# A change to a kernel

A Trainium2 kernel in raw Bass. Each change is traced through the code before it is run; then its result is given, and at the end why.

## The inputs

The reference program's inputs, by name, type and shape:

~~~text
L0_attn_hidden_states: float32 [1, 1024, 256]
L0_attn_Wq: float32 [256, 256]
L0_attn_Wk: float32 [256, 64]
L0_attn_Wv: float32 [256, 64]
L0_attn_Wo: float32 [256, 256]
L0_ffn_gate_w: float32 [60, 256]
L0_ffn_shared_gate_w: float32 [1, 256]
L0_ffn_w13: float32 [60, 352, 256]
L0_ffn_w2: float32 [60, 256, 176]
L0_ffn_se_gate_up_w: float32 [1408, 256]
L0_ffn_se_down_w: float32 [256, 704]
L0_c: float32 [1, 256]
L0_wmod: float32 [256, 1536]
~~~

## The kernel

This version passes the check below. Parts that the changes do not touch are left out, as marked.

~~~python
import concourse.bass as bass
from concourse import mybir
from contextlib import ExitStack
def adaln_layer(nc, x_in, cos_in, sin_in, c_in, wmod_in, wqkv_in, wo_in, wr_in, segu_in, sedn_in,
                w13_in, w2_in, w2any_in, h2rows, ychoice, out):
    f32, bf16, i32, u32 = mybir.dt.float32, mybir.dt.bfloat16, mybir.dt.int32, mybir.dt.uint32
    ALU, ACT, AX = mybir.AluOpType, mybir.ActivationFunctionType, mybir.AxisListType
    S, D = x_in.shape
    P = 128
    NT, NC = S // P, D // P
    HD, NH, NG = 16, 16, 4
    HP = 32
    AR = 4 * HD
    BM = 2 * HD
    BR = BM + 2
    NP = NH // 2
    QKV = (NH + 2 * NG) * HD
    NE, TOPK = 60, 4
    W1 = w13_in.shape[2]
    I13 = (W1 - D) // NC
    I = I13 // 2
    OWN = 112
    SHARED = I - OWN
    ISH = segu_in.shape[1] // 2
    SHH = ISH // 2
    NSC = (ISH + P - 1) // P
    SLAST = ISH - (NSC - 1) * P
    MAXOV = (S * TOPK) // P - 1
    EPS = 1e-5
    RING = 10
    LAPS = NE // RING
    BUFS = RING
    XBUFS = 2 * RING
    U = 2 * NG
    LEAD = NT + 2
    STEPS = U * NT
    Q_FILL, O_FILL = [4 * NT + 3], []
# ... lines 38 to 48 left out
    EARLY = NT - 2
    WARM = 14
    AT_BANK, WO_BANK, H2_BANK = (4, 5, 1, 2), (7, 4, 4, 5), (5, 7, 7, 4)
    NB = NE + MAXOV
    POOL_TILES = (2, 3, 5)
    ctx = ExitStack()
    with ctx:
        def sb(name, shape, dt=f32):
            return ctx.enter_context(nc.sbuf_tensor(name, shape, dt))
        def ps(name, shape):
            return ctx.enter_context(nc.psum_tensor(name, shape, f32))
        def sem(name):
            return ctx.enter_context(nc.semaphore(name))
# ... lines 62 to 65 left out
        QS = sb("QS", [P, 3 * 4 * 512 * 2], bf16)
        QT = sb("QT", [P, NP, S], bf16)
        QSB = sb("QSB", [P, NT, NH, AR], bf16)
        QTB = sb("QTB", [P, 2, 2, 512], bf16)
        KT = sb("KT", [P, NG, S], bf16)
        negm = sb("negm", [P, 2, 4, 4])
        SC = sb("SC", [P, 2048])
        VA = sb("VA", [P, NT, NG, HP])
        QSA = QS[:, 0:NT * NH * AR].rearrange("p (t h c) -> p t h c", t=NT, h=NH)
        QSf = QS[:, :].bitcast(f32)
        PT = [QSf[:, 2048 * b:2048 * b + 2048].rearrange("p (j q) -> p j q", j=4) for b in range(3)]
        OT = sb("OT", [P, 512])
        MOD = sb("MOD", [P, 2, D])
        modc = sb("modc", [P, 6, NC])
# ... lines 80 to 117 left out
        KSA = SC[:, :].bitcast(bf16).rearrange("p (t g c) -> p t g c", t=NT, g=NG)
        KSB = QS[:, NT * NH * AR:].rearrange("p (t g c) -> p t g c", t=NT, g=NG)
# ... lines 120 to 131 left out
        AT = qkv[:, :, :].rearrange("p t n -> p (t n)")[:, 0:NT * D].rearrange("p (t n) -> p t n", t=NT)
        KTB = xh[:, :, :].rearrange("p t n -> p (t n)").bitcast(bf16).rearrange("p (g s) -> p g s", g=NG)
        QSBf = QSB[:, :, :, :].rearrange("p t h c -> p (t h c)").bitcast(f32)
        SH = QTf[:, 0:NT * D].rearrange("p (t n) -> p t n", t=NT)
        OH = QTf[:, 2048:2048 + NT * TOPK * NE].rearrange("p (t k e) -> p t k e", t=NT, k=TOPK)
        PR = QSBf[:, 0:NT * TOPK * NE].rearrange("p (t k e) -> p t k e", t=NT, k=TOPK)
# ... lines 138 to 144 left out
        def carve(rows, width, n):
            at[0] += width * n
            return [QSf[0:rows, at[0] - width * (n - b):at[0] - width * (n - b) + width] for b in range(n)]
        qkvf, xhf = (v[:, :, :].rearrange("p t n -> p (t n)") for v in (qkv, xh))
        XG = carve(P, D, RING) + [qkvf[:, D * b:D * b + D] for b in range(XBUFS - RING)]
        XGT = carve(P, D, 2)
        YS = carve(P, D, 4) + [xhf[:, D * b:D * b + D] for b in range(BUFS - 4)]
        HS, HST = carve(P, 2 * I, 2), carve(P, 3 * P, 2)
        SL = [OT[:, I * b:I * b + I] for b in range(2)]
# ... lines 154 to 158 left out
        YG = [ringf[:, TOPK * D * t:TOPK * D * (t + 1)].rearrange("p (k n) -> p k n", k=TOPK) for t in range(NT)]
        EP = [ps(f"EP{p}", [P, 2, 512]) for p in range(2)]
        M2 = ps("M2", [P, 2, 512])
        PV = ps("PV", [P, 512])
        M3 = ps("M3", [P, 512])
        BANK = [EP[0][:, 0], EP[0][:, 1], EP[1][:, 0], EP[1][:, 1], M2[:, 0], M2[:, 1], PV[:, :], M3[:, :]]
        MR = [BANK[4], BANK[5], BANK[7]]
# ... lines 166 to 184 left out
        m_xt, m_xtev, m_gu, m_silu, m_h, m_ht, m_htev, m_y, m_yev = (sem(f"m_{n}") for n in ("xt", "xtev", "gu", "silu", "h", "ht", "htev", "y", "yev"))
# ... lines 186 to 189 left out
        def q_unit(n):
            return n % NG, n // NG
        QK = [(0, "K", 0, 0), (0, "Q", 0, 0), (0, "Q", 0, 2), (0, "K", 0, 2), (0, "Q", 0, 4), (0, "Q", 0, 6),
              (1, "K", 0, 0), (1, "K", 0, 2), (0, "K", 1, 0), (0, "K", 1, 2), (1, "K", 1, 0), (1, "K", 1, 2),
              (1, "Q", 0, 0), (1, "Q", 0, 2), (1, "Q", 0, 4), (1, "Q", 0, 6)]
        QK_COUNT, MOD_AT = (6, 6, 8, 8, 10, 12, 12, 16, 16, 16), (1, 8)
        def max_part(k):
            u, i = divmod(k, NT)
            return u, i % 4, i // 4
        tt1 = slice(NT // 2, NT)
        q1 = qkv[:, tt1, 0:NH * HD].rearrange("p t (h d) -> p t h d", d=HD)
        def q_part(h, i):
            return QSA[:, 4 * h:4 * h + 4, :, HD * i:HD * i + HD]
        def k_parts(buf, h, i, n):
            return buf[:, 4 * h:4 * h + 4, :, HD * i:HD * (i + n)]
        def residual(h, n):
            return qkv[:, 4 * h:4 * h + 4, n * HD:(NH if n == 0 else NH + NG) * HD].rearrange("p t (h d) -> p t h d", d=HD)
        def rope_parts(h, lo=0, hi=NH + NG):
            tt = slice(4 * h, 4 * h + 4)
            pr = qkv[:, tt, 0:(NH + NG) * HD].rearrange("p t (h i two) -> p t h i two", h=NH + NG, two=2)[:, :, lo:hi]
            cs = [w[:, tt, :].unsqueeze(2).to_broadcast([P, 4, hi - lo, 4]) for w in (cosr, sinr)]
            R = [rt[h][:, k].rearrange("p t (h i) -> p t h i", i=4)[:, :, lo:hi] for k in range(4)]
            return pr[:, :, :, 0:4, 0], pr[:, :, :, 0:4, 1], cs, R
        def qk_evac(item, bank):
            h, kind, part, j = item
            dst = QT if kind == "Q" else (KT, KTB)[part]
            return (dst[:, j:j + 2, 512 * h:512 * h + 512],
                    bank.bitcast(bf16).rearrange("p (j s) -> p j s", j=2))
        @block.sync
        def _(sp):
# ... lines 220 to 236 left out
            def load_pair(e, k):
                sp.dma_start(w13[:, k:k + 2, :], w13_in[bass.ds(e, 2), :, :].rearrange("e p n -> p e n")).then_inc(ld_w[k // 2], 16)
                sp.dma_start(w2[:, k // 2, :], w2_in[bass.ds(e * SHARED, 2 * SHARED), :]).then_inc(ld_w[k // 2], 16)
# ... lines 240 to 244 left out
            def expert(e, k):
                if k % 2 == 0:
                    sp.wait_ge(m_y, e - 2)
                    load_pair(e + 6, (k + 6) % RING)
            def overflow_weights(b, done):
                x = sp.value_load(ovei[0:1, bass.ds(b, 1)], min_val=0, max_val=NE - 1)
                sp.dma_start(w13[:, 0, 0:W1 - D], w13_in[bass.ds(x, 1), :, 0:W1 - D].rearrange("e p n -> p (e n)")).then_inc(done, 16)
                sp.dma_start(w13[0:OWN, 0, W1 - D:W1], w2any_in[bass.ds(x * I, OWN), :]).then_inc(done, 16)
                sp.dma_start(w2[0:SHARED, 0, :], w2any_in[bass.ds(x * I + OWN, SHARED), :]).then_inc(done, 16)
# ... lines 254 to 268 left out
            for b in range(1, BUFS):
                sp.wait_ge(y_st[b], 16 * (NE // BUFS))
            sp.wait_ge(y_st[0], nov * 16 + 16 * (NE // BUFS))
            for t in range(NT):
                sp.dma_start(YG[t], ychoice[TOPK * P * t:TOPK * P * (t + 1), :].rearrange("(p k) n -> p k n", k=TOPK)).then_inc(s_yg[t], 16)
# ... lines 274 to 282 left out
        def _(pool):
# ... lines 284 to 300 left out
            def parts_of_k_in_B(h):
                pool.wait_ge(s_ks, 1)
                pool.wait_ge(s_k1, 5 * h)
                for i in range(2):
                    pool.tensor_copy(k_parts(KSB, h, 4 * i + 1, 1), k_parts(KSA, h, 0, 1))
                    ins = pool.tensor_tensor(k_parts(KSB, h, 4 * i, 1), residual(h, NH), k_parts(KSA, h, 1, 1), ALU.subtract)
                ins.then_inc(s_kb, 1)
            def parts_of_q_in_B(h):
                tt = slice(4 * h, 4 * h + 4)
                pool.tensor_copy(QSB[:, tt, :, 0:HD], q_part(h, 0))
                pool.tensor_tensor(QSB[:, tt, :, HD:BM], residual(h, 0), q_part(h, 2), ALU.subtract).then_inc(s_qb, 1)
            def minus_max(u):
                g, qh = q_unit(u)
                part = QSB[:, 4 * qh:4 * qh + 4, 4 * g:4 * g + 4, :]
                pool.wait_ge(s_neg, u + 1)
                pool.tensor_copy(part[:, :, :, BM], negm[:, u % 2]).then_inc(s_negh, 1)
                pool.wait_ge(s_negh, u + 1)
                pool.tensor_tensor(part[:, :, :, BM + 1], negm[:, u % 2], part[:, :, :, BM], ALU.subtract).then_inc(s_negm, 1)
            def divide(u):
                g, qh = q_unit(u)
                o = OT[:, :].rearrange("p (t j c) -> p t j c", t=4, j=4)
                pool.wait_ge(s_minus1, 1)
                pool.wait_ge(a_free, 2 * u + 3)
                if u < U - 2:
                    pool.tensor_tensor(rsum[:, u % 2], o[:, :, :, HD], minus1[:, 0:16].rearrange("p (t j) -> p t j", t=4), ALU.pow).then_inc(s_rsum, 1)
                pool.wait_ge(s_rsum, u + 1)
                pool.tensor_tensor(AT[:, 4 * qh:4 * qh + 4, 4 * HD * g:4 * HD * (g + 1)].rearrange("p t (j d) -> p t j d", j=4),
                                   o[:, :, :, 0:HD], rsum[:, u % 2].unsqueeze(3).to_broadcast([P, 4, 4, HD]), ALU.mult).then_inc(s_div, 1)
# ... lines 329 to 331 left out
            def then(ins):
                turned[0] += 1
                ins.then_inc(s_turn, 1)
                pool.wait_ge(s_turn, turned[0])
            def turn_half_1(lo, hi):
                a, b, cs, R = rope_parts(1, lo, hi)
                pool.tensor_tensor(R[0], a, cs[0], ALU.mult)
                pool.tensor_tensor(R[1], b, cs[1], ALU.mult)
                pool.tensor_tensor(R[2], a, cs[1], ALU.mult)
                then(pool.tensor_tensor(R[3], b, cs[0], ALU.mult))
                pool.tensor_tensor(a, R[0], R[1], ALU.subtract)
                return pool.tensor_tensor(b, R[2], R[3], ALU.add)
# ... lines 344 to 381 left out
            pool.wait_ge(s_iota, 5)
            pool.tensor_copy(apart[:, :], numbers[:, 0:NB + BUFS - 1]).then_inc(s_iota, 1)
            for u in range(U - 1):
                minus_max(u + 1)
# ... lines 386 to 394 left out
            def rows_of(e, b, done):
                pool.indirect_dma_start(out=XG[b], out_offset=None, in_=h2rows,
                                        in_offset=bass.IndirectOffsetOnAxis(ap=tab[:, 0, e:e + 1], axis=0),
                                        bounds_check=S - 1, oob_is_err=False).then_inc(done, 16)
            def send(e, b):
                pool.indirect_dma_start(out=ychoice, out_offset=bass.IndirectOffsetOnAxis(ap=tab[:, 1, e:e + 1], axis=0),
                                        in_=YS[b], in_offset=None, bounds_check=S * TOPK - 1, oob_is_err=False).then_inc(y_st[b], 16)
            pool.wait_ge(h2_st, 32)
            pool.wait_ge(s_tab, 2)
# ... lines 404 to 409 left out
            for e in range(NE + 1):
                if ahead <= NE and ahead < XBUFS + 4 * e // 5:
                    pool.wait_ge(m_xt, ahead - XBUFS + 1)
                    rows_of(ahead, ahead % XBUFS, xg_ld[ahead % XBUFS])
                    ahead += 1
# ... lines 415 to 418 left out
            with pool.If(nov > 1):
                with pool.Fori(1, nov) as i:
                    n = MAXOV - 1
                    late, spare = tab[:, :, NE:NB], small[:, 0:2 * n].bitcast(u32).rearrange("p (k b) -> p k b", k=2)
                    nil = zero[:, 0:1].unsqueeze(2).to_broadcast([P, 2, n])
                    pool.wait_ge(y_st[0], i * 16 + 16 * (NE // BUFS))
                    pool.tensor_tensor(spare, late[:, :, 1:n + 1], nil, ALU.add).then_inc(m_next, 1)
                    pool.wait_ge(m_next, i * 2 - 1)
# ... lines 427 to 443 left out
        def _(act):
            act.wait_ge(ld_c, 16)
            nc.scalar.activation(ccol[:, 1, :], ccol[:, 0, :], ACT.Exp, scale=-1.0).then_inc(s_ec, 1)
            def modulated(dst, bank, tp, k):
                for c in range(NC):
                    ins = nc.scalar.activation(dst[:, c, 256 * tp:256 * tp + 256].rearrange("p (t n) -> p t n", t=2),
                                               bank.rearrange("p (t c n) -> p t c n", t=2, c=NC)[:, :, c, :], ACT.Identity,
                                               scale=modc[:, k + 1, c:c + 1], bias=modc[:, k, c:c + 1])
                return ins
            act.wait_ge(s_modc, 1)
            def rows_T1(tp):
                act.wait_ge(s_tr, tp + 1)
                modulated(hT, BANK[3 + tp], tp, 0).then_inc(s_trev, 1)
            def q_copy(h, i, o):
                return nc.scalar.activation(q_part(h, i), q_part(h, o), ACT.Copy)
# ... lines 459 to 472 left out
            def qk(n):
                act.wait_ge(s_qk, n + 1)
                dst, src = qk_evac(QK[n], BANK[n % 4])
                nc.scalar.activation(dst, src, ACT.Copy).then_inc(s_qkA, 1)
            def later_mod(b):
                act.wait_ge(s_mod, b + 2)
                if b == 0:
                    ins = nc.scalar.activation(MOD[:, :, :], BANK[6].rearrange("p (b n) -> p b n", b=2), ACT.Copy)
                else:
                    ins = nc.scalar.activation(modc[:, 3:5, :], BANK[6][:, 2 * NC:4 * NC].rearrange("p (k c) -> p k c", k=2), ACT.Copy)
                ins.then_inc(s_modev, 1)
            for n in range(1, 6):
# ... lines 485 to 500 left out
            def take_B(u):
                act.wait_ge(m_fill, Q_FILL[u])
                src = MR[(Q_FILL[u] - 1) % 3].bitcast(bf16).rearrange("p (j s) -> p j s", j=2)
                nc.scalar.activation(QTB[0:AR + BR, u % 2], src[0:AR + BR], ACT.Copy).then_inc(a_free, 1)
            def take_output(u):
                act.wait_ge(m_fill, O_FILL[u])
                nc.scalar.activation(OT[:, :], MR[(O_FILL[u] - 1) % 3], ACT.Copy).then_inc(a_free, 1)
            def take_sums(u):
                act.wait_ge(pv_step, NT * (u + 1))
                if u:
                    act.wait_ge(s_div, u)
                nc.scalar.activation(OT[:, :], PV[:, :], ACT.Copy).then_inc(s_atev, 1)
            def attention_T(tp):
                act.wait_ge(s_at, tp + 1)
                for c in range(NC):
                    ins = nc.scalar.activation(hT[:, c, 256 * tp:256 * tp + 256].rearrange("p (t n) -> p t n", t=2),
                                               BANK[AT_BANK[tp]].rearrange("p (t c n) -> p t c n", t=2, c=NC)[:, :, c, :], ACT.Copy)
                ins.then_inc(s_trev, 1)
            def rows_T2(tp):
                act.wait_ge(s_tr2, tp + 1)
                modulated(h2T, BANK[H2_BANK[tp]], tp, 3).then_inc(s_tr2ev, 1)
            def router_exp(h):
                act.wait_ge(s_ld, h + 1)
                tt = slice(4 * h, 4 * h + 4)
                nc.scalar.activation(probs[:, tt, :], probs[:, tt, :], ACT.Exp).then_inc(s_pe, 1)
            take_B(0)
            later_mod(1)
            for n in range(STEPS):
# ... lines 529 to 533 left out
                for p in range(2):
                    act.wait_ge(e_fill, 2 * n + p + 1)
                    if n >= 3 and p == 0:
                        act.wait_ge(pv_step, n - 2)
                    nc.scalar.activation(PT[n % 3][:, 2 * p:2 * p + 2, :], EP[p][:, :, :], ACT.Exp, scale=HD ** -0.5).then_inc(e_done, 1)
                if s == 0 and u:
                    take_sums(u - 1)
# ... lines 541 to 553 left out
            router_exp(1)
            nc.scalar.activation(sgate[:, 0, :], sgate[:, 1, :], ACT.Exp, scale=-1.0).then_inc(s_pe, 1)
            def shared_evac(t):
                act.wait_ge(s_shtr, t + 1)
                if t:
                    act.wait_ge(s_dn, t)
                nc.scalar.activation(shT[:, 0:4, :], BANK[4].rearrange("p (c n) -> p c n", c=4), ACT.Copy)
                nc.scalar.activation(shT[:, 4, :], BANK[5][:, 0:P], ACT.Copy)
                nc.scalar.activation(shT[0:SLAST, 5, :], BANK[5][0:SLAST, P:2 * P], ACT.Copy).then_inc(s_shT, 1)
            def shared_silu(t):
                act.wait_ge(s_gate, t + 1)
                if t:
                    act.wait_ge(s_shh, t)
                nc.scalar.activation(shg.rearrange("p (a n) -> p a n", a=2), EP[0][:, :, 0:SHH], ACT.Silu).then_inc(s_silu, 1)
            act.wait_ge(s_raw, 1)
            nc.scalar.activation(shg, shg, ACT.Silu).then_inc(s_silu, 1)
            shared_silu(1)
            shared_evac(0)
            for t in range(2, EARLY):
                shared_silu(t)
                shared_evac(t - 1)
                if t < 4:
                    ch = slice(16 * (t - 2), 16 * (t - 2) + 16)
                    act.wait_ge(s_iota, 4)
                    act.wait_ge(s_eq, t - 1)
                    nc.scalar.activation(values[:, ch, 1, :], by_block[:, ch, :], ACT.Copy, scale=one_up[:, 0:1]).then_inc(s_lo, 1)
            shared_evac(EARLY - 1)
            def silu(e, b, first=False):
                act.wait_ge(m_gu, e + 1)
                if not first:
                    act.wait_ge(m_h, e - 1)
                nc.scalar.activation(SL[b], BANK[b][:, 0:I], ACT.Silu).then_inc(m_silu, 1)
            for k in range(RING):
                silu(k, k % 2, first=k < 2)
            with act.Fori(1, LAPS - 1) as o:
                for k in range(RING):
                    silu(o * RING + k, k % 2)
            for e in range(NE - RING, NE + 1):
                silu(e, e % 2)
            act.wait_ge(s_over, 1)
            nov = act.value_load(novi[0:1, 0:1], min_val=1, max_val=MAXOV)
            with act.If(nov > 1):
                with act.Fori(1, nov) as i:
                    act.wait_ge(m_gu, i + (NE + 1))
                    act.wait_ge(m_h, i + NE)
                    nc.scalar.activation(SL[0], BANK[0][:, 0:I], ACT.Silu).then_inc(m_silu, 1)
            def weighted(t):
                act.wait_ge(s_yg[t], 16)
                for k in range(TOPK):
                    nc.scalar.activation(YG[t][:, k, :], YG[t][:, k, :], ACT.Copy, scale=top[:, t, k:k + 1]).then_inc(s_weighted, 1)
            shared_silu(NT - 2)
            shared_silu(NT - 1)
            shared_evac(NT - 2)
            weighted(POOL_TILES[0])
            weighted(POOL_TILES[1])
            shared_evac(NT - 1)
            weighted(POOL_TILES[2])
        @block.vector
        def _(dve):
            count = [0]
            def then(ins):
                count[0] += 1
                ins.then_inc(dv, 1)
                dve.wait_ge(dv, count[0])
            def statistics(h, var_sem):
                for t in range(4 * h, 4 * h + 4):
                    ins = nc.vector.bn_stats(stats[:, t, :], x[:, t, :])
                then(ins)
                for t in range(4 * h, 4 * h + 4):
                    ins = nc.vector.bn_aggr(mv[:, t, :], stats[:, t, :])
                then(ins)
                nc.vector.tensor_scalar(veps[:, 4 * h:4 * h + 4], mv[:, 4 * h:4 * h + 4, 1], EPS, None, ALU.add).then_inc(var_sem, 1)
            def normalise(h, done):
                for t in range(4 * h, 4 * h + 4):
                    ins = nc.vector.tensor_scalar(xh[:, t, 0:D], x[:, t, :], mv[:, t, 0:1], rstd[:, t:t + 1], ALU.subtract, ALU.mult)
                ins.then_inc(done, 1)
# ... lines 630 to 632 left out
            dve.wait_ge(s_ec, 1)
            then(nc.vector.tensor_scalar(ccol[:, 2, :], ccol[:, 1, :], 1.0, None, ALU.add))
            then(nc.vector.reciprocal(ccol[:, 2, :], ccol[:, 2, :]))
            then(nc.vector.tensor_tensor(ccol[:, 3, :], ccol[:, 0, :], ccol[:, 2, :], ALU.mult))
            dve.wait_ge(s_const, 1)
            for c in range(NC):
                ins = nc.vector.tensor_scalar(crep[:, c, :], ones[:, :], ccol[:, 3, c:c + 1], None, ALU.mult)
            ins.then_inc(s_crep, 1)
            for h in range(2):
# ... lines 642 to 645 left out
                if h == 0:
                    dve.wait_ge(s_mod, 1)
                    nc.vector.tensor_copy(modc[:, 0, :], BANK[0][:, 0:NC])
                    nc.vector.tensor_scalar(modc[:, 1, :], BANK[0][:, NC:2 * NC], 1.0, None, ALU.add).then_inc(s_modc, 1)
            dve.wait_ge(ld_rope, 32)
            dve.wait_ge(s_qkvev, 4)
# ... lines 652 to 677 left out
            def take():
                ring[0] += 1
                taken[0] += 1
                dve.wait_ge(m_fill, ring[0])
                return MR[(ring[0] - 1) % 3]
            def row_max(k, heads):
                u, q, c = max_part(k)
                if k % NT == 0 and u >= 2:
                    dve.wait_ge(s_neg, u - 1)
                for j in heads:
                    src = take()
                    nc.vector.tensor_reduce(out=mx[:, u % 2, q, j, c:c + 1], in_=src, axis=AX.X, op=ALU.max).then_inc(m_free, 1)
                if k % NT == NT - 1 and heads[0] == 0:
                    minus_max(u)
            def minus_max(u):
                dve.wait_ge(m_free, 4 * NT * (u + 1))
                if u >= 2:
                    dve.wait_ge(s_negm, u - 1)
                nc.vector.tensor_reduce(out=negm[:, u % 2], in_=mx[:, u % 2], axis=AX.X, op=ALU.max, negate=True).then_inc(s_neg, 1)
            def take_output():
                g, qh = q_unit(U - 1)
                take()
                o = BANK[0].rearrange("p (t j c) -> p t j c", t=4, j=4)
                then(nc.vector.reciprocal(rsum[:, 0], o[:, :, :, HD]))
                nc.vector.tensor_tensor(AT[:, 4 * qh:4 * qh + 4, 4 * HD * g:4 * HD * (g + 1)].rearrange("p t (j d) -> p t j d", j=4),
                                        o[:, :, :, 0:HD], rsum[:, 0].unsqueeze(3).to_broadcast([P, 4, 4, HD]), ALU.mult).then_inc(m_free, 1)
# ... lines 704 to 718 left out
            dve.wait_ge(s_modev, 2)
            nc.vector.tensor_scalar(modc[:, 4, :], modc[:, 4, :], 1.0, None, ALU.add).then_inc(s_mod1, 1)
            for k in range(2):
                g0 = gtmp[:, 0, :]
                g1 = gtmp[:, 1, :]
                nc.vector.tensor_scalar(g0, MOD[:, k, :], 0.0, 2.0, ALU.is_ge, ALU.mult)
                then(nc.vector.scalar_tensor_tensor(out=g1, in0=MOD[:, k, :], scalar=-1.0, in1=MOD[:, k, :], op0=ALU.mult, op1=ALU.max))
                then(nc.vector.tensor_scalar(g1, g1, 0.25, None, ALU.max))
                then(nc.vector.scalar_tensor_tensor(out=MOD[:, k, :], in0=g0, scalar=-1.0, in1=g1, op0=ALU.add, op1=ALU.mult))
                if k == 0:
# ... lines 729 to 732 left out
            def second_norm(h):
                for tp in (2 * h, 2 * h + 1):
                    dve.wait_ge(s_ao, tp + 1)
                    nc.vector.tensor_tensor(x[:, 2 * tp:2 * tp + 2, :], x[:, 2 * tp:2 * tp + 2, :],
                                            BANK[WO_BANK[tp]].rearrange("p (t n) -> p t n", t=2), ALU.add).then_inc(s_x1, 1)
                dve.wait_ge(s_x1, 2 * h + 2)
                statistics(h, s_var2)
                if h == 0:
                    take_output()
                dve.wait_ge(s_rstd, h + 3)
                normalise(h, s_h2)
            def shared_mul(t):
                dve.wait_ge(s_silu, t + 1)
                dve.wait_ge(s_up, t + 1)
                if t >= 2:
                    dve.wait_ge(s_shtr, t - 1)
                nc.vector.tensor_tensor(shh[t % 2].rearrange("p (a n) -> p a n", a=2), shg.rearrange("p (a n) -> p a n", a=2),
                                        EP[1][:, :, 0:SHH], ALU.mult).then_inc(s_shh, 1)
            def shared_out(t):
                dve.wait_ge(s_dn, t + 1)
                nc.vector.scalar_tensor_tensor(out=SH[:, t, :], in0=BANK[6 + t % 2][:, 0:D], scalar=sgate[:, 0, t:t + 1],
                                               in1=MOD[:, 1, :], op0=ALU.mult, op1=ALU.mult).then_inc(s_sh, 1)
# ... lines 755 to 757 left out
            def router(h):
                tt = slice(4 * h, 4 * h + 4)
                wide4 = lambda v: v[:, tt].unsqueeze(2).to_broadcast([P, 4, NE])
                dve.wait_ge(s_lg, h + 1)
                then(nc.vector.reduce_max(mxl[:, tt], lg[:, tt, 0:NE], AX.X))
# ... lines 763 to 786 left out
            router(1)
            then(nc.vector.tensor_scalar(sgate[:, 1, :], sgate[:, 0, :], 1.0, None, ALU.add))
            then(nc.vector.reciprocal(sgate[:, 0, :], sgate[:, 1, :]))
            shared_mul(1)
            cnt, nov, inc, off = (sm[:, 64 * (k + 1):64 * (k + 1) + NE] for k in range(4))
            base = sm[:, 4 * P:4 * P + NE]
            thr = sm[:, 400:400 + NT - 1]
            nc.vector.tensor_scalar(thr, iotaf[:, 1:NT], float(P), None, ALU.mult)
            then(nc.vector.tensor_scalar(base, iotaf[:, 0:NE], float(P), None, ALU.mult))
            dve.wait_ge(s_rank, 1)
            rank = BANK[7][:, 0:NT * NE].rearrange("p (t e) -> p t e", t=NT)
# ... lines 798 to 810 left out
            def whole(dst, src, n, done, count):
                then(nc.vector.tensor_scalar(dst, src, 0.5 * (1 - n), 1.0 / n, ALU.add, ALU.mult))
                then(nc.vector.tensor_scalar(dst, dst, float(3 * 2 ** 22), None, ALU.add))
                nc.vector.tensor_scalar(dst, dst, -float(3 * 2 ** 22), None, ALU.add).then_inc(done, 1)
                dve.wait_ge(done, count)
            def choices(h):
                tt, ch = slice(4 * h, 4 * h + 4), slice(16 * h, 16 * h + 16)
                then(nc.vector.tensor_tensor(PR[:, tt], OH[:, tt], slot[:, tt, :].unsqueeze(2).to_broadcast([P, 4, TOPK, NE]), ALU.mult))
                then(nc.vector.reduce_sum(slotk[:, ch], PR[:, tt].rearrange("p t k e -> p (t k) e"), AX.X))
                whole(blk[:, ch], slotk[:, ch], P, s_slot, h + 1)
                then(nc.vector.scalar_tensor_tensor(out=row[:, ch], in0=blk[:, ch], scalar=-float(P), in1=slotk[:, ch], op0=ALU.mult, op1=ALU.add))
                nc.vector.tensor_tensor(by_block[:, ch, :], iotaf[:, 0:NB].unsqueeze(1).to_broadcast([P, 16, NB]),
                                        blk[:, ch].unsqueeze(2).to_broadcast([P, 16, NB]), ALU.is_equal).then_inc(s_eq, 1)
                nc.vector.tensor_tensor(by_row[:, ch, :], iotaf[:, :].unsqueeze(1).to_broadcast([P, 16, P]),
                                        row[:, ch].unsqueeze(2).to_broadcast([P, 16, P]), ALU.is_equal).then_inc(s_one, 1)
            def table():
# ... lines 827 to 830 left out
                dve.wait_ge(s_read, 1)
                nc.vector.tensor_scalar(none, lo, 0.0, None, ALU.is_equal)
                whole(tile, hi, TOPK, s_tab, 1)
                nc.vector.scalar_tensor_tensor(out=k, in0=tile, scalar=-float(TOPK), in1=hi, op0=ALU.mult, op1=ALU.add)
                nc.vector.tensor_tensor(apart[:, 0:NB], apart[:, 0:NB], none, ALU.mult)
                then(nc.vector.scalar_tensor_tensor(out=token, in0=tile, scalar=float(P), in1=lo, op0=ALU.mult, op1=ALU.add))
                then(nc.vector.tensor_scalar(token, token, -1.0, None, ALU.add))
                nc.vector.tensor_tensor(lo, token, apart[:, 0:NB], ALU.add)
                then(nc.vector.scalar_tensor_tensor(out=hi, in0=token, scalar=float(TOPK), in1=apart[:, 0:NB], op0=ALU.mult, op1=ALU.add))
# ... lines 840 to 847 left out
            shared_out(1)
            shared_mul(3)
            shared_out(2)
            table()
            for t in range(4, EARLY):
                shared_mul(t)
                shared_out(t - 1)
            nc.vector.tensor_scalar(novi[0:1, 0:1], inc[0:1, NE - 1:NE], 1.0, None, ALU.max)
            ove = PR.rearrange("p t k e -> p (t k) e")[0:1, 0:MAXOV]
            then(nc.vector.tensor_tensor(ove, inc[0:1, :].unsqueeze(1).to_broadcast([1, MAXOV, NE]),
                                         iotaf[0:1, 0:MAXOV].unsqueeze(2).to_broadcast([1, MAXOV, NE]), ALU.is_le))
            then(nc.vector.reduce_sum(slotk[0:1, 0:MAXOV], ove, AX.X))
            nc.vector.tensor_scalar(ovei[0:1, 0:MAXOV], slotk[0:1, 0:MAXOV], float(NE - 1), None, ALU.min).then_inc(s_over, 1)
            def hidden_T(p1, b, both=True):
                dve.wait_ge(m_ht, p1)
                if both:
                    nc.vector.tensor_copy(HST[b][:, 0:P], BANK[4 + b][:, 0:P])
                    nc.vector.tensor_copy(HST[b][0:OWN, P:3 * P], BANK[4 + b][0:OWN, P:3 * P]).then_inc(m_htev, 1)
                else:
                    nc.vector.tensor_copy(HST[b][0:SHARED, 0:P], BANK[4 + b][0:SHARED, 0:P])
                    nc.vector.tensor_copy(HST[b][0:OWN, P:2 * P], BANK[4 + b][0:OWN, P:2 * P]).then_inc(m_htev, 1)
            def rows_T(e1, b):
                dve.wait_ge(m_xt, e1)
                for c in range(NC):
                    ins = nc.vector.tensor_scalar(XGT[b][:, c * P:(c + 1) * P], BANK[2 + b][:, c * P:(c + 1) * P], modc[:, 4, c:c + 1], modc[:, 3, c:c + 1],
                                                  ALU.mult, ALU.add)
                ins.then_inc(m_xtev, 1)
            def hidden(e1, b, pb):
                dve.wait_ge(m_silu, e1)
                nc.vector.tensor_tensor(HS[pb][:, I * b:I * b + I], SL[b], BANK[b][:, I:2 * I], ALU.mult).then_inc(m_h, 1)
            def result(e, k, sent):
                dve.wait_ge(m_y, e + 1)
                if sent is not None:
                    dve.wait_ge(y_st[k % BUFS], sent)
                nc.vector.tensor_tensor(YS[k % BUFS], BANK[6 + k % 2][:, 0:D], MOD[:, 1, :], ALU.mult).then_inc(m_yev, 1)
            def pair(q, e, k, sent, before=2, first_rows=True):
                b = (k // 2) % 2
                if first_rows:
                    rows_T(e + 2, 1)
                if before >= 1:
                    hidden_T(q, 1 - b)
                hidden(e + 1, 0, b)
                if before >= 2:
                    for i in range(2):
                        result(e - 4 + i, (k - 4 + i) % RING, sent(i))
                rows_T(e + 3, 0)
                hidden(e + 2, 1, b)
            rows_T(1, 0)
            rows_T(2, 1)
            shared_out(EARLY - 1)
            for e in range(0, NE, 2):
                pair(e // 2, e, e, lambda i: 16 * ((e - 4 + i) // BUFS) if e - 4 + i >= BUFS else None, e // 2, e > 0)
            hidden_T(NE // 2, 1)
            hidden(NE + 1, 0, 0)
            for e in (NE - 4, NE - 3):
                result(e, e, 16 * (e // BUFS))
            hidden_T(NE // 2 + 1, 0, both=False)
            for e in (NE - 2, NE - 1, NE):
                result(e, e, 16 * (e // BUFS))
            dve.wait_ge(s_over, 1)
            nov_r = dve.value_load(novi[0:1, 0:1], min_val=1, max_val=MAXOV)
            with dve.If(nov_r > 1):
                with dve.Fori(1, nov_r) as i:
                    rows_T(i + (NE + 1), 0)
                    hidden(i + (NE + 1), 0, 0)
                    hidden_T(i + (NE // 2 + 1), 0, both=False)
                    result(i + NE, 0, i * 16 + 16 * (NE // BUFS))
            def combine(tiles, ends=True):
                for t in tiles:
                    dve.wait_ge(s_yg[t], 16)
                for k in range(TOPK):
                    for t in tiles:
                        ins = nc.vector.scalar_tensor_tensor(out=x[:, t, :], in0=YG[t][:, k, :], scalar=top[:, t, k:k + 1],
                                                             in1=x[:, t, :], op0=ALU.mult, op1=ALU.add)
                        if k == TOPK - 1 and (ends or t < NT - 1):
                            ins.then_inc(s_fin, 1)
                    if k < TOPK - 1 or not ends:
                        then(ins)
            shared_mul(NT - 2)
            dve.wait_ge(s_base, 1)
            combine((0, 1))
            shared_mul(NT - 1)
            shared_out(NT - 2)
            dve.wait_ge(s_sh, NT - 1)
            then(nc.vector.tensor_tensor(x[:, NT - 2, :], x[:, NT - 2, :], SH[:, NT - 2, :], ALU.add))
# ... lines 933 to 938 left out
        def _(pe):
            mm, tr = nc.tensor.matmul, nc.tensor.transpose
            I_ = ident[:, :]
            def transpose_tiles(src, bank, tp):
                for t in range(2):
                    for c in range(NC):
                        o = (t * NC + c) * P
                        ins = tr(bank[:, o:o + P], src[:, 2 * tp + t, c * P:(c + 1) * P], I_)
                return ins
            def mod_columns(k, bank):
                for m in range(2):
                    for d in range(NC):
                        for c in range(NC):
                            o = (k + m) * D + d * P
                            at = (2 * (k > 0) + m) * NC + d
                            ins = mm(bank[:, at:at + 1], wmod[:, c, o:o + P], ccol[:, 3, c:c + 1], start=c == 0, stop=c == NC - 1)
                return ins
            pe.wait_ge(s_const, 2)
            for n in range(WARM):
                mm(BANK[7].rearrange("p (a n) -> p a n", a=4), onesb[:, :], onesb[:, :].unsqueeze(1).to_broadcast([P, 4, P]), start=True, stop=True)
            pe.wait_ge(s_crep, 1)
            pe.wait_ge(ld_mod[0], 16)
            mod_columns(0, BANK[0]).then_inc(s_mod, 1)
            pe.wait_ge(s_ident, 2)
            def rows_T1(tp):
                pe.wait_ge(s_h, tp // 2 + 1)
                transpose_tiles(xh, BANK[3 + tp], tp).then_inc(s_tr, 1)
# ... lines 966 to 977 left out
            def later_mod(b):
                if b == 0:
                    pe.wait_ge(ld_mod[1], 16)
                    pe.wait_ge(s_qkvev, NT)
                else:
                    pe.wait_ge(s_modev, b)
                if b == 0:
                    for i, k in enumerate((2, 5)):
                        for c in range(NC):
                            ins = mm(BANK[6][:, i * D:(i + 1) * D], crep[:, c, :], wmod[:, c, k * D:(k + 1) * D], start=c == 0, stop=c == NC - 1)
                else:
                    ins = mod_columns(3, BANK[6])
                ins.then_inc(s_mod, 1)
            def transpose_qk(item, bank, done):
                h, kind, part, j = item
                b = bank.bitcast(bf16)
                if kind == "Q":
                    pe.wait_ge(s_qa, h + 1)
                else:
                    pe.wait_ge(*((s_kb, h + 1) if part else (s_k1, 5) if h else (s_ks, 1)))
                for i in range(2):
                    for t in range(4):
                        if kind == "Q":
                            src = QSA[:, 4 * h + t, 2 * (j + i):2 * (j + i) + 2, :].rearrange("p h c -> p (h c)")
                        else:
                            src = (KSA, KSB)[part][:, 4 * h + t, j + i, :]
                        o = (4 * i + t) * P
                        ins = tr(b[:, o:o + P], src, identb[:, :])
                ins.then_inc(done, 1)
            def transpose_later(n):
                if n >= 5:
                    pe.wait_ge(s_qkA, n - 4)
                elif n == 4:
                    pe.wait_ge(s_k0, 1)
                transpose_qk(QK[n], BANK[n % 4], s_qk)
# ... lines 1013 to 1021 left out
            def fill(taker):
                n = len(took)
                took.append(taker)
                if n >= 3:
                    pe.wait_ge(took[n - 3], took[:n - 2].count(took[n - 3]))
                return MR[n % 3]
            def scores_for_max(k, heads):
                u, q, c = max_part(k)
                g, qh = q_unit(u)
                q0 = (4 * qh + q) * P
                for j in heads:
                    rows = slice(AR * (j % 2), AR * (j % 2) + AR)
                    mm(fill(m_free), QT[rows, 2 * g + j // 2, q0:q0 + P], KT[rows, g, 512 * c:512 * c + 512], start=True, stop=True).then_inc(m_fill, 1)
            def transpose_B(u):
                g, qh = q_unit(u)
                pe.wait_ge(s_qb, qh + 1)
                pe.wait_ge(s_negm, u + 1)
                b = fill(a_free).bitcast(bf16)
                for j in range(2):
                    for t in range(4):
                        o = (4 * j + t) * P
                        h = 4 * g + 2 * j
                        ins = tr(b[0:AR + BR, o:o + P], QSB[:, 4 * qh + t, h:h + 2, :].rearrange("p h c -> p (h c)")[:, 0:AR + BR], identb[:, :])
                ins.then_inc(m_fill, 1)
            def transpose_output(u):
                pe.wait_ge(s_atev, u + 1)
                b = fill(a_free if u < U - 1 else m_free)
                if u == U - 1:
                    b = BANK[0]
                for t in range(4):
                    ins = tr(b[:, t * P:(t + 1) * P], OT[:, t * P:(t + 1) * P], I_)
                ins.then_inc(m_fill, 1)
# ... lines 1054 to 1066 left out
            def output(n):
                u, tt = divmod(n, NT)
                g, qh = q_unit(u)
                pe.wait_ge(e_done, 2 * n + 2)
                if tt == 0 and u:
                    pe.wait_ge(s_atev, u)
                for j in range(4):
                    ins = mm(PV[HP * j:HP * j + HP, :], VA[:, tt, g, :], PT[n % 3][:, j, :], start=tt == 0, stop=tt == NT - 1)
                ins.then_inc(pv_step, 1)
            def attention_T(tp):
                transpose_tiles(AT, BANK[AT_BANK[tp]], tp).then_inc(s_at, 1)
            def project(tp):
                pe.wait_ge(s_wog, 1)
                pe.wait_ge(s_trev, NT // 2 + tp + 1)
                for t in range(2):
                    for c in range(NC):
                        ins = mm(BANK[WO_BANK[tp]][:, t * D:(t + 1) * D], hT[:, c, (2 * tp + t) * P:(2 * tp + t + 1) * P],
                                 wog[:, c, :], start=c == 0, stop=c == NC - 1)
                ins.then_inc(s_ao, 1)
            def rows_T2(tp):
                pe.wait_ge(s_h2, tp // 2 + 1)
                transpose_tiles(xh, BANK[H2_BANK[tp]], tp).then_inc(s_tr2, 1)
# ... lines 1089 to 1145 left out
            def logits(tiles):
                for t in tiles:
                    pe.wait_ge(s_tr2ev, t // 2 + 1)
                    for c in range(NC):
                        ins = mm(BANK[6][:, t * (NE + 1):(t + 1) * (NE + 1)], h2T[:, c, t * P:(t + 1) * P], wr[:, c, :],
                                 start=c == 0, stop=c == NC - 1)
                return ins
            def shared_half(t, part, a):
                for c in range(NC):
                    o = part * ISH + a * SHH
                    ins = mm(EP[part][:, a, 0:SHH], h2T[:, c, t * P:(t + 1) * P], segu[:, c, o:o + SHH], start=c == 0, stop=c == NC - 1)
                return ins
            def shared_in(t, part, done):
                if t:
                    pe.wait_ge(s_shh if part else s_silu, t)
                shared_half(t, part, 0)
                shared_half(t, part, 1).then_inc(done, 1)
# ... lines 1163 to 1174 left out
            def ranks():
                pe.wait_ge(s_mask, 2)
                for t in range(NT):
                    for s in range(t):
                        mm(BANK[7][:, t * NE:(t + 1) * NE], onesb[:, :], mask[:, s, :], start=s == 0, stop=False)
                    mm(BANK[7][:, t * NE:(t + 1) * NE], upper[:, :], mask[:, t, :], start=t == 0, stop=True)
                for t in range(NT):
                    ins = mm(BANK[6][:, 0:NE], onesb[:, :], mask[:, t, :], start=t == 0, stop=t == NT - 1)
                ins.then_inc(s_rank, 1)
            def shared_T(t):
                pe.wait_ge(s_shh, t + 1)
                if t:
                    pe.wait_ge(s_shT, t)
                for c in range(NSC):
                    w = P if c < NSC - 1 else SLAST
                    ins = tr(BANK[4 + c // 4][0:w, (c % 4) * P:(c % 4 + 1) * P], shh[t % 2][:, c * P:c * P + w], I_)
                ins.then_inc(s_shtr, 1)
            def shared_down(t):
                pe.wait_ge(s_shT, t + 1)
                if t >= 2:
                    pe.wait_ge(s_sh, t - 1)
                else:
                    pe.wait_ge((s_cnt, s_slot)[t], 1)
                for c in range(NSC):
                    w = P if c < NSC - 1 else SLAST
                    ins = mm(BANK[6 + t % 2][:, 0:D], shT[0:w, c, :], sedn[0:w, c, :], start=c == 0, stop=c == NSC - 1)
                ins.then_inc(s_dn, 1)
# ... lines 1202 to 1208 left out
            def cells(h):
                pe.wait_ge(s_one, h + 1)
                pe.wait_ge(s_lo, h + 1)
                pe.wait_ge(s_hi, h + 1)
                if h == 0:
                    pe.wait_ge(s_shT, 3)
                for i in range(16 * h, 16 * h + 16):
                    ins = mm(BANK[5][:, 256:256 + 2 * NB], by_row[:, i, :], values[:, i].rearrange("p v b -> p (v b)"),
                             start=i == 0, stop=i == NT * TOPK - 1)
                if h == 1:
                    ins.then_inc(s_cells, 1)
            for t in range(3, EARLY):
                shared_in(t, 0, s_gate)
                shared_down(t - 2)
                if t == 4:
                    cells(1)
                else:
                    shared_T(t - 1)
                shared_in(t, 1, s_up)
# ... lines 1228 to 1234 left out
            def rows(b, q, ld, n):
                pe.wait_ge(ld, n)
                for c in range(NC):
                    ins = tr(BANK[2 + b][:, c * P:(c + 1) * P], XG[q][:, c * P:(c + 1) * P], I_)
                ins.then_inc(m_xt, 1)
            def gate_up(e1, b, r):
                pe.wait_ge(m_xtev, e1)
                for c in range(NC):
                    ins = mm(BANK[b][:, 0:I13], XGT[b][:, c * P:(c + 1) * P], w13[:, r, c * I13:(c + 1) * I13], start=c == 0, stop=c == NC - 1)
                ins.then_inc(m_gu, 1)
            def hidden_T(e, b, both=True):
                pe.wait_ge(m_h, e)
                H = BANK[4 + b]
                if both:
                    tr(H[:, 0:P], HS[b][:, OWN:OWN + 2 * SHARED], I_)
                    tr(H[0:OWN, P:2 * P], HS[b][:, 0:OWN], I_)
                    tr(H[0:OWN, 2 * P:3 * P], HS[b][:, 2 * I - OWN:2 * I], I_).then_inc(m_ht, 1)
                else:
                    tr(H[0:OWN, P:2 * P], HS[b][:, 0:OWN], I_)
                    tr(H[0:SHARED, 0:P], HS[b][:, OWN:I], I_).then_inc(m_ht, 1)
            def down_own(p1, b, s, experts=2):
                pe.wait_ge(m_htev, p1)
                for i in range(experts):
                    mm(BANK[6 + i][:, 0:D], HST[b][0:OWN, (1 + i) * P:(2 + i) * P], w13[0:OWN, 2 * s + i, W1 - D:W1], start=True, stop=False)
            def down_shared(b, s, experts=2):
                for i in range(experts):
                    half = slice(SHARED * i, SHARED * i + SHARED)
                    mm(BANK[6 + i][:, 0:D], HST[b][half, 0:P], w2[half, s, :], start=False, stop=True).then_inc(m_y, 1)
            def pair(q, e, k, loads, nxt, before=2):
                s, b = (k // 2) % (RING // 2), (k // 2) % 2
                pe.wait_ge(ld_w[s], loads)
                gate_up(e + 1, 0, 2 * s)
                if before >= 1:
                    r = (k + 1) % XBUFS
                    rows(1, r, xg_ld[r], nxt(1))
                    hidden_T(e, 1 - b)
                if before >= 2:
                    down_shared(b, (s - 2) % (RING // 2))
                gate_up(e + 2, 1, 2 * s + 1)
                r = (k + 2) % XBUFS
                rows(0, r, xg_ld[r], nxt(2))
                if before >= 1:
                    if before >= 2:
                        pe.wait_ge(m_yev, e - 2)
                    else:
                        pe.wait_ge(s_sh, EARLY)
                    down_own(q, 1 - b, (s - 1) % (RING // 2))
            rows(0, 0, xg_ld[0], 16)
            rows(1, 1, xg_ld[1], 16)
            shared_down(EARLY - 1)
            for q in range(RING // 2):
                pair(q, 2 * q, 2 * q, 32, lambda i: 16 * ((2 * q + i) // XBUFS + 1), q)
            with pe.Fori(0, (LAPS - 2) // 2) as o:
                for k in range(RING, 3 * RING, 2):
                    pair(o * RING + k // 2, o * (2 * RING) + k, k, o * 64 + 32 * (k // RING + 1),
                         lambda i: o * (2 * RING // XBUFS * 16) + 16 * ((k + i) // XBUFS + 1))
            for e in range(NE - RING, NE, 2):
                pair(e // 2, e, e, 32 * LAPS, lambda i: 16 * ((e + i) // XBUFS + 1))
            pe.wait_ge(ld_w[0], 32 * LAPS + 48)
            gate_up(NE + 1, 0, 0)
            hidden_T(NE, 1)
            down_shared(0, RING // 2 - 2)
            pe.wait_ge(m_yev, NE - 2)
            down_own(NE // 2, 1, RING // 2 - 1)
            hidden_T(NE + 1, 0, both=False)
            down_shared(1, RING // 2 - 1)
            pe.wait_ge(m_yev, NE - 1)
            down_own(NE // 2 + 1, 0, 0, experts=1)
            down_shared(0, 0, experts=1)
            pe.wait_ge(s_over, 1)
            nov = pe.value_load(novi[0:1, 0:1], min_val=1, max_val=MAXOV)
            with pe.If(nov > 1):
                with pe.Fori(1, nov) as i:
                    pe.wait_ge(o_ld, i * 48)
                    rows(0, 0, xg_ld[0], i * 16 + 16 * (NE // XBUFS + 1))
                    gate_up(i + (NE + 1), 0, 0)
                    hidden_T(i + (NE + 1), 0, both=False)
                    pe.wait_ge(m_yev, i + NE)
                    down_own(i + (NE // 2 + 1), 0, 0, experts=1)
                    down_shared(0, 0, experts=1)
            pe.wait_ge(m_yev, NE)
# ... lines 1316 to 1324 left out
def kernel(**inputs):
# ... lines 1326 to 1329 left out
    S, D = a["attn_hidden_states"].shape[1:]
    P, NC = 128, D // 128
    E, I2, _ = a["ffn_w13"].shape
    I = I2 // 2
    half = 8
    inv = (np.float32(1.0) / np.float32(10000.0) ** (np.arange(0, half, 2, dtype=np.float32) / np.float32(half))).astype(np.float32)
    ang = np.arange(S, dtype=np.float32)[:, None] * inv[None, :]
    table = lambda f: np.ascontiguousarray(f(ang).astype(np.float32).reshape(S // P, P, half // 2).transpose(1, 0, 2))
    arrays = {
        "x": a["attn_hidden_states"][0],
# ... lines 1340 to 1362 left out
    args = [nc.dram_tensor("in_" + k, v.shape, f32, kind="ExternalInput").ap() for k, v in arrays.items()]
    tables = [nc.dram_tensor(k, shape, f32, kind="Internal").ap() for k, shape in
              (("h2rows", (S, D)), ("ychoice", (S * 4, D)))]
    o = nc.dram_tensor("out", (S, D), f32, kind="ExternalOutput").ap()
# ... lines 1367 to 1370 left out
~~~

## The check

Each version is built for the chip and then run in the instruction-level simulator with its race detector on. The run must end, and the outputs must be finite and agree with the reference within bounds. A version can fail by a data race, a semaphore race, a deadlock, NaN or inf, wrong values, a read of memory that it has not written, or a refusal by the build. The simulator fills memory that was never written with NaN and refuses most reads of bytes that still belong to an earlier tile.

## Change 1, to the kernel above

~~~diff
--- before.py
+++ after.py
@@ -583,17 +583,31 @@
                 if not first:
                     act.wait_ge(m_h, e - 1)
                 nc.scalar.activation(SL[b], BANK[b][:, 0:I], ACT.Silu).then_inc(m_silu, 1)
+            def rows_T(e1, b):
+                act.wait_ge(m_xt, e1)
+                for c in range(NC):
+                    ins = nc.scalar.activation(XGT[b][:, c * P:(c + 1) * P], BANK[2 + b][:, c * P:(c + 1) * P], ACT.Identity,
+                                               scale=modc[:, 4, c:c + 1], bias=modc[:, 3, c:c + 1])
+                ins.then_inc(m_xtev, 1)
+            rows_T(1, 0)
+            rows_T(2, 1)
             for k in range(RING):
                 silu(k, k % 2, first=k < 2)
+                if k:
+                    rows_T(k + 2, (k + 1) % 2)
             with act.Fori(1, LAPS - 1) as o:
                 for k in range(RING):
                     silu(o * RING + k, k % 2)
+                    rows_T(o * RING + (k + 2), (k + 1) % 2)
             for e in range(NE - RING, NE + 1):
                 silu(e, e % 2)
+                if e < NE:
+                    rows_T(e + 2, (e + 1) % 2)
             act.wait_ge(s_over, 1)
             nov = act.value_load(novi[0:1, 0:1], min_val=1, max_val=MAXOV)
             with act.If(nov > 1):
                 with act.Fori(1, nov) as i:
+                    rows_T(i + (NE + 1), 0)
                     act.wait_ge(m_gu, i + (NE + 1))
                     act.wait_ge(m_h, i + NE)
                     nc.scalar.activation(SL[0], BANK[0][:, 0:I], ACT.Silu).then_inc(m_silu, 1)
@@ -866,12 +880,6 @@
                 else:
                     nc.vector.tensor_copy(HST[b][0:SHARED, 0:P], BANK[4 + b][0:SHARED, 0:P])
                     nc.vector.tensor_copy(HST[b][0:OWN, P:2 * P], BANK[4 + b][0:OWN, P:2 * P]).then_inc(m_htev, 1)
-            def rows_T(e1, b):
-                dve.wait_ge(m_xt, e1)
-                for c in range(NC):
-                    ins = nc.vector.tensor_scalar(XGT[b][:, c * P:(c + 1) * P], BANK[2 + b][:, c * P:(c + 1) * P], modc[:, 4, c:c + 1], modc[:, 3, c:c + 1],
-                                                  ALU.mult, ALU.add)
-                ins.then_inc(m_xtev, 1)
             def hidden(e1, b, pb):
                 dve.wait_ge(m_silu, e1)
                 nc.vector.tensor_tensor(HS[pb][:, I * b:I * b + I], SL[b], BANK[b][:, I:2 * I], ALU.mult).then_inc(m_h, 1)
@@ -880,23 +888,18 @@
                 if sent is not None:
                     dve.wait_ge(y_st[k % BUFS], sent)
                 nc.vector.tensor_tensor(YS[k % BUFS], BANK[6 + k % 2][:, 0:D], MOD[:, 1, :], ALU.mult).then_inc(m_yev, 1)
-            def pair(q, e, k, sent, before=2, first_rows=True):
+            def pair(q, e, k, sent, before=2):
                 b = (k // 2) % 2
-                if first_rows:
-                    rows_T(e + 2, 1)
                 if before >= 1:
                     hidden_T(q, 1 - b)
                 hidden(e + 1, 0, b)
                 if before >= 2:
                     for i in range(2):
                         result(e - 4 + i, (k - 4 + i) % RING, sent(i))
-                rows_T(e + 3, 0)
                 hidden(e + 2, 1, b)
-            rows_T(1, 0)
-            rows_T(2, 1)
             shared_out(EARLY - 1)
             for e in range(0, NE, 2):
-                pair(e // 2, e, e, lambda i: 16 * ((e - 4 + i) // BUFS) if e - 4 + i >= BUFS else None, e // 2, e > 0)
+                pair(e // 2, e, e, lambda i: 16 * ((e - 4 + i) // BUFS) if e - 4 + i >= BUFS else None, e // 2)
             hidden_T(NE // 2, 1)
             hidden(NE + 1, 0, 0)
             for e in (NE - 4, NE - 3):
@@ -908,7 +911,6 @@
             nov_r = dve.value_load(novi[0:1, 0:1], min_val=1, max_val=MAXOV)
             with dve.If(nov_r > 1):
                 with dve.Fori(1, nov_r) as i:
-                    rows_T(i + (NE + 1), 0)
                     hidden(i + (NE + 1), 0, 0)
                     hidden_T(i + (NE // 2 + 1), 0, both=False)
                     result(i + NE, 0, i * 16 + 16 * (NE // BUFS))
@@ -1263,6 +1265,8 @@
             def pair(q, e, k, loads, nxt, before=2):
                 s, b = (k // 2) % (RING // 2), (k // 2) % 2
                 pe.wait_ge(ld_w[s], loads)
+                if before >= 1:
+                    pe.wait_ge(m_h, e - 1)
                 gate_up(e + 1, 0, 2 * s)
                 if before >= 1:
                     r = (k + 1) % XBUFS
@@ -1291,6 +1295,7 @@
             for e in range(NE - RING, NE, 2):
                 pair(e // 2, e, e, 32 * LAPS, lambda i: 16 * ((e + i) // XBUFS + 1))
             pe.wait_ge(ld_w[0], 32 * LAPS + 48)
+            pe.wait_ge(m_h, NE - 1)
             gate_up(NE + 1, 0, 0)
             hidden_T(NE, 1)
             down_shared(0, RING // 2 - 2)
~~~

### Trace

1. Hunks in order.
 - ACT: `rows_T(e1, b)` added. It waits `m_xt`, reads `BANK[2 + b]` and `modc[:, 3:5]`, writes `XGT[b]`, and increments `m_xtev`. Calls come twice before the silu loop, after each silu except k=0 and e=NE, and in the overflow loop.
 - DVE: `rows_T` and all its calls are removed, together with the `first_rows` argument.
 - PE `pair`: `pe.wait_ge(m_h, e - 1)` before `gate_up(e + 1, 0, ...)` when `before >= 1`.
 - PE tail: `pe.wait_ge(m_h, NE - 1)` before `gate_up(NE + 1, 0, 0)`.

2. Operand legality. `activation(..., ACT.Identity, scale=modc[:, 4, c:c + 1], bias=modc[:, 3, c:c + 1])` computes func(scale*in + bias) with [P,1] pointer operands. The Trainium skill's ScalarE page gives that form and allows PSUM input. Source and destination are fp32 slices of [128,128]. The removed tensor_scalar computed in*modc4 + modc3, so the formula agrees up to rounding. Routing is settled before these rows, so no selection can flip.

3. Are `modc[:, 3]` and `modc[:, 4]` ready on ACT? ACT writes both in `later_mod(1)`. DVE waits `s_modev` 2, adds 1 to column 4, and only later runs `second_norm`, which has waits between its dependent instructions. `s_h2` then reaches PE's `rows_T2`, and `s_tr2` reaches ACT. The ordering holds well before `m_xt` 1.

4. Counts. The bank of 512 columns split as t=2, c=NC, n=128 gives NC=2, D=256. NE=60, RING=10, LAPS=6.
 - PE rows: two at the start, one in pair 0, two in each of 29 more pairs, so `m_xt` ends at 61.
 - ACT: `rows_T` 1 and 2; k=1..9 gives 3..11; o=1..4 gives 12..51; e=50..59 gives 52..61. The total is 61, and e=60 correctly calls none.
 - Parity: e1=3 at k=1 uses b=0, and PE's third `rows` uses bank 0. e1=12 at o=1, k=0 uses b=1, and PE's twelfth also uses b=1. e1=61 at e=59 uses b=0, matching PE.
 - Overflow: PE's rows make `m_xt` 61+i with b=0, and ACT calls `rows_T(i + (NE + 1), 0)`. These agree.

5. Could ACT overwrite `XGT[b]` while a matmul still reads it? `rows_T(3, 0)` replaces what `gate_up(1)` reads. It waits `m_xt` 3, raised by the `rows(0, ...)` that follows `gate_up(1)` and `gate_up(2)` on PE. `rows_T(4, 1)` waits `m_xt` 4, raised after `gate_up(3)`. The Trainium skill's TensorE page says MATMULs start and complete in program order, so these increments cover the reads. In overflow, `m_xt` 62 follows `gate_up(61)`.

6. Could PE rewrite `BANK[2 + b]` while ACT reads it? In pair e=2, `rows(1)` (fourth) writes BANK[3] after `gate_up(3)` waited `m_xtev` 3, so `rows_T(2)` is done. `rows(0)` (fifth) comes after `gate_up(4)` waited `m_xtev` 4, so `rows_T(3)` is done. In overflow, `rows(0, 0)` follows `gate_up(61)`, which waited 61. Only the last of two activations increments; ACT's queue is strict FIFO, and the increment fires on the last one's completion.

7. What did the moved increment carry before? On DVE, `rows_T(e + 3)` stood after `hidden(e + 1)`, so `m_xtev` also told PE that BANK[0] had been read. On ACT it stands after a silu only, so the loss must be made good at each gate_up.
 - `gate_up(e + 1)` into BANK[0] needs `hidden(e - 1)`: the new wait `m_h` e-1. For e=2 that is 1; for e=58 it is 57.
 - `gate_up(e + 2)` into BANK[1] needs `hidden(e)`: `hidden_T(e, 1 - b)` waits `m_h` e earlier in the same pair.
 - `gate_up(61)` needs `hidden(59)`: the tail wait on 59.
 - In overflow, i=1 needs `hidden(61)`: `hidden_T(NE + 1, ...)` waited 61, and each later trip is covered by the wait in the previous trip's `hidden_T`.
 Silu reads precede hidden through `m_silu`. All four places close.

8. Pair 0 has no new wait. BANK[0] and BANK[1] were last read by `shared_silu(EARLY - 1)`, and BANK[2] and BANK[3] by `shared_mul(EARLY - 1)`. ACT's `shared_evac(EARLY - 1)` needs a `shared_T(EARLY - 1)`, which waits `s_shh` EARLY, after both reads. Its exact position falls in lines left out. PE's own position before `rows(0, 0)` is untouched by the change, and `shared_down(EARLY - 1)`, ahead of the first gate_up, waits `s_shT` EARLY.

9. DVE lost its waits on `m_xt`; what else hung on them? `hidden(1)` writes `HS[0]` in QS after `m_silu` 1, which follows `m_gu` 1 from PE, so the earlier PE readers of QS stay ordered. Later, `HS[b]` is rewritten at pair e after `hidden_T(q)` waited `m_ht` q, which lies behind PE's `hidden_T(e - 2)`, its reader. `HST` is rewritten after `m_ht` q, behind `down_own` and `down_shared` of its old contents. YS is written after `m_y`, behind the gather that waits `h2_st`.

10. Is the first ACT write of `XGT` ordered after DVE's earlier use of QS? The printed chain is table, `s_tab`, Pool gather, `xg_ld`, PE rows, `m_xt` 1. By_row readers in `cells` precede on PE. DVE work after `table` and ahead of the expert pairs writes `shh`, `ove` in QSB, `SH` in QT and small tensors. Exact aliases are partly left out.

11. Deadlock, middle pair e=20.
 - PE waits `m_h` 19: DVE's `hidden(19)` in pair 18 needs `m_silu` 19, from ACT's silu(18), which needs `m_gu` 19 from PE pair 18.
 - PE `gate_up(21)` waits `m_xtev` 21: ACT's `rows_T(21)` follows silu(19) (`m_gu` 20, `m_h` 18) and needs `m_xt` 21; PE issued those in pair 18.
 - PE raises `m_xt` 22. ACT does silu(20) with `m_gu` 21 and `m_h` 19, then `rows_T(22)`.
 - PE `hidden_T(20)` needs `m_h` 20, from silu(19). `down_shared` gives `m_y` 18. `gate_up(22)` has `m_xtev` 22.
 - DVE: `hidden_T(10)`, `hidden(21)` with `m_silu` 21, results 16 and 17, so `m_yev` 18 frees PE's `down_own`; ACT's silu(21) then gives `hidden(22)`.
 Every wait points to work already issued or unblocked.

12. Ends. Start: ACT rows_T 1 and 2, silu(0), silu(1), then `rows_T(3)`; PE raises `m_xt` 3 after `gate_up(2)`, which needs only 1 and 2. Omitting the k=0 call is therefore consistent. `shared_evac(EARLY - 1)` precedes `rows_T(1)` on ACT, so `shared_down(EARLY - 1)` does not starve. Tail: `rows_T(61)` follows silu(59), which needs `m_gu` 60 and `m_h` 58; silu(60) then takes `m_gu` 61. Overflow: PE rows, ACT rows_T, PE gate_up, ACT silu, DVE hidden, PE hidden_T; no cycle.

13. Semaphores. `m_xtev` now has one incrementing engine, ACT; `m_h` still has only DVE. Waits are monotone counts. Register expressions `e - 1` and `o * RING + (k + 2)` have the form of the neighbouring waits.

14. Weighing: no fault found. The riskiest access is `gate_up` writing BANK[0] and BANK[1] over values `hidden` may still read, now that `m_xtev` no longer implies it. `pe.wait_ge(m_h, e - 1)`, `hidden_T`'s `m_h` e and the tail `pe.wait_ge(m_h, NE - 1)` close it. The residual doubt is the unseen aliases of QS. The forecast is a pass.

Verdict before the run: it passes the check (chance of passing: 90 in 100).

### Result

The version passed the check. It also gave the right result on a Trainium2 chip.

## Why change 1 passed

A near version failed with a data race:

~~~text
PsumBankConflict: PSUM bank conflict (core 0): PE WRITE(EP0) and the earlier DVE READ(EP0) both use PSUM bank 0, partitions 0-31, and nothing orders them: the earlier instruction is DVE instruction #460 and engine PE is only synchronized with DVE instructions through #453.
Prior Instruction I-2690 : DVE TensorTensor wait:S[m_silu]>=1 out=[dt.float32@QS_set+4096:[[6144, 128], [1, 176]]] in=[dt.float32@OT_set:[[512, 128], [1, 176]], dt.float32@EP0_set+176:[[1024, 128], [1, 176]]] op=AluOpType.mult  update:S[m_h]++1
[cut]
~~~

From that version to this one:

~~~diff
--- before.py
+++ after.py
@@ -1266,4 +1266,6 @@
                 s, b = (k // 2) % (RING // 2), (k // 2) % 2
                 pe.wait_ge(ld_w[s], loads)
+                if before >= 1:
+                    pe.wait_ge(m_h, e - 1)
                 gate_up(e + 1, 0, 2 * s)
                 if before >= 1:
@@ -1294,4 +1296,5 @@
                 pair(e // 2, e, e, 32 * LAPS, lambda i: 16 * ((e + i) // XBUFS + 1))
             pe.wait_ge(ld_w[0], 32 * LAPS + 48)
+            pe.wait_ge(m_h, NE - 1)
             gate_up(NE + 1, 0, 0)
             hidden_T(NE, 1)
~~~

The weak place is BANK[0]: `gate_up(e + 1, 0, ...)` overwrites what `hidden(e - 1)` reads on DVE. With `rows_T` on DVE, `m_xtev` also counted that read as done. On ACT, `rows_T(e + 1)` follows `silu(e - 1)`, which waits only `m_h` e-2, one short (at e=2 it is `silu(1)`, called with `first=True`, which waits for no `m_h` at all). The new `pe.wait_ge(m_h, e - 1)` supplies the missing count.

The near version lacks it. Its message gives DVE TensorTensor I-2690, waiting `m_silu` 1 and reading EP0 columns 176 to 351 of bank 0: that is `hidden(1)`, with I=176. The PE write is not named; it is likely `gate_up(3, 0, ...)` at e=2, where the new line waits `m_h` 1.

By DVE queue order the line is decisive at e=2 and e=4 only. From e=6, the previous pair's `pe.wait_ge(m_yev, e - 2)` awaits a `result` that DVE issues after the needed `hidden`. BANK[1] is kept by `hidden_T(e, 1 - b)`, which waits `m_h` e before `gate_up(e + 2, 1, ...)`.

The rule comes from message and skill: two engines on one PSUM bank and quadrant must be ordered, reads and writes alike.

The trace in hindsight. The forecast was right, and step 7 decided it: it saw that the moved `m_xtev` no longer proves DVE's read. One phrase there is too wide: "the loss must be made good at each gate_up". Recounted, an existing wait covers more. In pair 4 PE waits `m_yev` 2, so `result(1)` is done, and DVE issues that after `hidden(5)`. In pair 58 it waits `m_yev` 56, behind `hidden(59)`, so the tail wait on 59 is spare by queue order (not run without it). The new wait decides at e=2 and e=4.

The counts in steps 4, 11 and 12 hold when recounted. Steps 8 and 10 rested partly on left-out lines; the simulator pass settles their doubts for the checker, and the chip run gave the right result.

To carry over. When work that raises a semaphore moves to another engine, list what that increment proved through its old queue's order, and check the first pipeline trips separately, where other waits that would cover the loss are not yet active.
